# Sharing the per-tile Q-window loads of the main message loop between the SP and Activation DMA queues

A Trainium2 kernel in raw Bass, reviewed for correctness before it was run.

## The reference

~~~python
import numpy as np
import jax
import jax.numpy as jnp
def _softmax(x, axis=-1):
    return jax.nn.softmax(x, axis=axis)
def _gelu(x):
    return jax.nn.gelu(x, approximate=True)
def _silu(x):
    return jax.nn.silu(x)
def _sigmoid(x):
    return jax.nn.sigmoid(x)
def _layernorm(x, axis=-1, eps=1e-05):
    m = jnp.mean(x, axis=axis, keepdims=True)
    v = jnp.var(x, axis=axis, keepdims=True)
    return (x - m) / jnp.sqrt(v + eps)
def _scatter_add(tgt, idx, src, axis=0):
    return tgt.at[idx].add(src)
def _segment_sum(src, seg, n):
    return jax.ops.segment_sum(src, seg, n)
kernel_name = 'mk_gnn_preln_d1_gnn_r8_4cb004'
def setup_inputs(seed: int=0):
    np.random.seed(seed)
    _w = jnp.asarray
    def _rec_inputs():
        import jax
        import jax.numpy as jnp
        _gk = jax.random.key(seed)
        x = -0.0001006 + 1 * jax.random.normal(jax.random.fold_in(_gk, 1), (6250, 96), jnp.float32)
        src = jax.random.randint(jax.random.fold_in(_gk, 2), (100000,), 0, 6250, jnp.int32)
        dst = jnp.minimum((6250 * jax.random.uniform(jax.random.fold_in(_gk, 3), (100000,)) ** 2.0).astype(jnp.int32), 49999)
        _o = jnp.argsort(dst, stable=True)
        src = src[_o]
        dst = dst[_o]
        edge_attr_4 = 0.000714719 + 1.00021 * jax.random.normal(jax.random.fold_in(_gk, 11), (100000, 4), jnp.float32)
        return (x, src, dst, edge_attr_4)
    x, src, dst, edge_attr_4 = _rec_inputs()
    def _L0_gnn_setup():
        import jax, jax.numpy as jnp
        import numpy as np
        EPS = 1e-05
        def _mlp(h, W, b, gamma, beta):
            h = jax.nn.relu(h @ W + b)
            mu = jnp.mean(h, axis=0)
            var = jnp.mean(jnp.square(h - mu), axis=0)
            return gamma * (h - mu) * jax.lax.rsqrt(var + EPS) + beta
        key = jax.random.key(seed)
        ks = jax.random.split(key, 10)
        N, E, C_in, C_out, E_dim = (6250, 100000, 96, 96, 4)
        x = jax.random.normal(ks[0], (N, C_in), dtype=jnp.float32)
        edge_index = jax.random.randint(ks[1], (2, E), 0, N, dtype=jnp.int64)
        edge_attr = jax.random.normal(ks[2], (E, E_dim), dtype=jnp.float32)
        s = lambda fan_in: 1.0 / np.sqrt(fan_in)
        W_node = jax.random.uniform(ks[3], (C_in, C_out), jnp.float32, -s(C_in), s(C_in))
        b_node = jnp.zeros((C_out,), jnp.float32)
        g_node = jnp.ones((C_out,), jnp.float32)
        beta_node = jnp.zeros((C_out,), jnp.float32)
        W_edge = jax.random.uniform(ks[4], (E_dim, C_out), jnp.float32, -s(E_dim), s(E_dim))
        b_edge = jnp.zeros((C_out,), jnp.float32)
        g_edge = jnp.ones((C_out,), jnp.float32)
        beta_edge = jnp.zeros((C_out,), jnp.float32)
        M_in = 2 * C_in + C_out
        W_msg = jax.random.uniform(ks[5], (M_in, C_out), jnp.float32, -s(M_in), s(M_in))
        b_msg = jnp.zeros((C_out,), jnp.float32)
        g_msg = jnp.ones((C_out,), jnp.float32)
        beta_msg = jnp.zeros((C_out,), jnp.float32)
        return dict(x=x, edge_index=edge_index, edge_attr=edge_attr, W_node=W_node, b_node=b_node, g_node=g_node, beta_node=beta_node, W_edge=W_edge, b_edge=b_edge, g_edge=g_edge, beta_edge=beta_edge, W_msg=W_msg, b_msg=b_msg, g_msg=g_msg, beta_msg=beta_msg)
    _L0_gnn_all = _L0_gnn_setup()
    _L0_gnn_in = {k: v for k, v in _L0_gnn_all.items() if k in ('W_node', 'b_node', 'g_node', 'beta_node', 'W_edge', 'b_edge', 'g_edge', 'beta_edge', 'W_msg', 'b_msg', 'g_msg', 'beta_msg')}
    del _L0_gnn_all
    return {'x': x, 'src': src, 'dst': dst, 'edge_attr_4': edge_attr_4, 'L0_gnn_W_node': _L0_gnn_in['W_node'], 'L0_gnn_b_node': _L0_gnn_in['b_node'], 'L0_gnn_g_node': _L0_gnn_in['g_node'], 'L0_gnn_beta_node': _L0_gnn_in['beta_node'], 'L0_gnn_W_edge': _L0_gnn_in['W_edge'], 'L0_gnn_b_edge': _L0_gnn_in['b_edge'], 'L0_gnn_g_edge': _L0_gnn_in['g_edge'], 'L0_gnn_beta_edge': _L0_gnn_in['beta_edge'], 'L0_gnn_W_msg': _L0_gnn_in['W_msg'], 'L0_gnn_b_msg': _L0_gnn_in['b_msg'], 'L0_gnn_g_msg': _L0_gnn_in['g_msg'], 'L0_gnn_beta_msg': _L0_gnn_in['beta_msg']}
def reference(x, src, dst, edge_attr_4, L0_gnn_W_node, L0_gnn_b_node, L0_gnn_g_node, L0_gnn_beta_node, L0_gnn_W_edge, L0_gnn_b_edge, L0_gnn_g_edge, L0_gnn_beta_edge, L0_gnn_W_msg, L0_gnn_b_msg, L0_gnn_g_msg, L0_gnn_beta_msg):
    import jax
    import jax.numpy as jnp
    def _L0_gnn_ref(x, edge_index, edge_attr, W_node, b_node, g_node, beta_node, W_edge, b_edge, g_edge, beta_edge, W_msg, b_msg, g_msg, beta_msg):
        import jax, jax.numpy as jnp
        import numpy as np
        EPS = 1e-05
        def _mlp(h, W, b, gamma, beta):
            h = jax.nn.relu(h @ W + b)
            mu = jnp.mean(h, axis=0)
            var = jnp.mean(jnp.square(h - mu), axis=0)
            return gamma * (h - mu) * jax.lax.rsqrt(var + EPS) + beta
        node_feat = _mlp(x, W_node, b_node, g_node, beta_node)
        edge_feat = _mlp(edge_attr, W_edge, b_edge, g_edge, beta_edge)
        row, col = (edge_index[0], edge_index[1])
        message = jnp.concatenate([x[row], x[col], edge_feat], axis=1)
        message = _mlp(message, W_msg, b_msg, g_msg, beta_msg)
        agg = jax.ops.segment_sum(message, col, num_segments=node_feat.shape[0])
        return agg + node_feat
    edge_index = jnp.stack([src, dst])
    h = jnp.maximum(_layernorm(x, axis=-1), 0.0)
    x = x + _L0_gnn_ref(h, edge_index, edge_attr_4, L0_gnn_W_node, L0_gnn_b_node, L0_gnn_g_node, L0_gnn_beta_node, L0_gnn_W_edge, L0_gnn_b_edge, L0_gnn_g_edge, L0_gnn_beta_edge, L0_gnn_W_msg, L0_gnn_b_msg, L0_gnn_g_msg, L0_gnn_beta_msg)
    return x
_drawn_inputs = setup_inputs
def setup_inputs(seed=0):
    import zlib
    import numpy as np
    out = dict(_drawn_inputs(seed))
    spreads = {'L0_gnn_b_node': (0.0, 0.576),
     'L0_gnn_g_node': (1.0, 0.6),
     'L0_gnn_beta_node': (0.0, 0.8),
     'L0_gnn_b_edge': (0.0, 0.1),
     'L0_gnn_g_edge': (1.0, 0.2),
     'L0_gnn_beta_edge': (0.0, 0.286),
     'L0_gnn_b_msg': (0.0, 0.1),
     'L0_gnn_g_msg': (1.0, 0.2),
     'L0_gnn_beta_msg': (0.0, 0.1)}
    factors = {}
    for name, (base, spread) in spreads.items():
        noise = np.random.default_rng([zlib.crc32(name.encode()), seed]).standard_normal(out[name].shape)
        drawn = base * np.exp(spread * noise) if base else spread * noise
        out[name] = jnp.asarray(drawn.astype(out[name].dtype))
    for name, factor in factors.items():
        out[name] = (out[name] * factor).astype(out[name].dtype)
    return out
~~~

## The kernel before

This version passed the check below.

Parts that the change does not touch are left out, as marked.

~~~python
import concourse.bass as bass
from concourse import mybir
from contextlib import ExitStack
N, E, C, EF = 6250, 100000, 96, 4
P = 128
TILE = P
TPG = 4
GROUP = TPG * TILE
NG = -(-E // GROUP)
NTILES = NG * TPG
LAST_EDGES = E - (NG - 1) * GROUP
LAST_TILES = -(-LAST_EDGES // TILE)
LAST_ROWS = LAST_EDGES - (LAST_TILES - 1) * TILE
EP = NG * GROUP
WIN = 96
NB = -(-(N + WIN) // P)
NP = NB * P
NQ = -(-NB // 4)
EPS = 1e-5
STACK = (("hi", "hi"), ("hi", "mid"), ("hi", "lo"), ("mid", "hi"), ("mid", "mid"), ("lo", "hi"))
EROWS = EF + 1
KROWS = len(STACK) * EROWS
TWIN = 30
REL_T, REL_G = KROWS, KROWS + 3
KX = KROWS + 6
ROWS, ROW_F = EP // 1024, 1024
ROW_LAST = E - (ROWS - 1) * ROW_F
SPLIT_F = EROWS * EP // P
BODY = 4
LOOPS = NG // BODY
RAW = 12
RING = 60
AHEAD = 3
IDX_W = NTILES
LN_CHUNK = 10
RAW_CHUNK = 2
NODE_CHUNK = -(-N // LOOPS)
GEN_WINS = -(-N // WIN)
M1 = C + 1
RAMP_AT = P
WN_AT = RAMP_AT + WIN
BM_AT = WN_AT + 4 * C
VEC_AT = BM_AT + C
HOT_AT = VEC_AT + 7
PACKED = HOT_AT + TWIN + WIN
P1_LOOPS = NG // 8
P1_TAIL = NG % 8 // 2
Q_LOOPS = 3
RAW_LOOPS = 3
P1_PEELED = Q_LOOPS + RAW_LOOPS
MLP_CHUNK = N // (P1_LOOPS + 1)
HW = WIN + C + 1
W_GATHER, W_SCALES, W_DIAG = (8, 4), 9, 2
def graph_layer(nc, x_rows, x_nodes, x_t, src_cols, dst_cols, dst_rows, row_bases, tile_bases, edge_rows, packed, w_edge,
                out_t):
    fp32, bf16, i32 = mybir.dt.float32, mybir.dt.bfloat16, mybir.dt.int32
    ALU, ACT, AX = mybir.AluOpType, mybir.ActivationFunctionType, mybir.AxisListType.X
    p_table = nc.dram_tensor("p_table", (NP, C), fp32, kind="Internal").ap()
    q_table = nc.dram_tensor("q_table", (NP, C), fp32, kind="Internal").ap()
    x_stack = nc.dram_tensor("x_stack", (KX, EP), bf16, kind="Internal").ap()
    with ExitStack() as ctx:
        def sb(name, shape, dt=fp32):
            return ctx.enter_context(nc.sbuf_tensor(name, shape, dt))
        def sem(name):
            return ctx.enter_context(nc.semaphore(name))
# ... lines 66 to 78 left out
        src_idx = sb("src_idx", [P, NTILES], i32)
        bases = sb("bases", [1, NG + NTILES], i32)
        row_base = sb("row_base", [ROWS, 10], i32)
        r_sb = sb("r_sb", [P, 2, 2 * GROUP])
        rel, rel_sq = r_sb[0:ROWS, 0, :], r_sb[0:ROWS, 1, :]
        hm = sb("hm", [P, BODY, TPG, HW])
        rel_out = hm[:, :, :, :].rearrange("p j t w -> p (j t w)").bitcast(bf16)[0:ROWS, 0:6 * ROW_F].rearrange(
            "p (k f) -> p k f", k=6)
        w3q = sb("w3q", [P, BODY, TPG, C])
        dst_i = w3q[:, :, :, :].rearrange("p j t c -> p (j t c)").bitcast(i32)[0:ROWS, 0:ROW_F]
        hot_n = sb("hot_n", [P, 2, GROUP])
        zeros = sb("zeros", [P, NP // 10])
        gram = sb("gram", [M1, M1])
        gen_i = sb("gen_i", [P, TPG], i32)
        far4 = sb("far4", [P, TPG])
        edge_st = sb("edge_st", [C, NG, 6])
        node_st = sb("node_st", [C, P1_LOOPS + 1, 6])
        ln_buf = sb("ln_buf", [P, 2, 6 * (NB + RAW * TPG)])
# ... lines 97 to 117 left out
        pa = ctx.enter_context(nc.psum_tensor("pa", [P, 2, 512], fp32))
        pb = ctx.enter_context(nc.psum_tensor("pb", [P, 2, 512], fp32))
        pc = ctx.enter_context(nc.psum_tensor("pc", [P, 2, 512], fp32))
        pd = ctx.enter_context(nc.psum_tensor("pd", [P, 2, 512], fp32))
        B_NODE, G_NODE, BT_NODE, G_EDGE, BT_EDGE, G_MSG, BT_MSG = range(7)
# ... lines 123 to 140 left out
        h_kept = sem("h_kept")
        p_made = sem("p_made")
        p_kept = sem("p_kept")
        p_stored = sem("p_stored")
        q_made = sem("q_made")
        q_kept = sem("q_kept")
        q_stored = sem("q_stored")
        node_made = sem("node_made")
        node_relu = sem("node_relu")
        node_stat = sem("node_stat")
        split_step = sem("split_step")
        raw_done = [sem(f"raw_done{k}") for k in range(RAW // RAW_CHUNK)]
        agg_zeroed = sem("agg_zeroed")
        stack_stored = sem("stack_stored")
        we_ready = sem("we_ready")
        we_placed = sem("we_placed")
        bad_ready = sem("bad_ready")
        bad_counted = sem("bad_counted")
        flag_ready = sem("flag_ready")
        res_in = sem("res_in")
        sqrt_asked = sem("sqrt_asked")
        sqrt_done = sem("sqrt_done")
        shift_ready = sem("shift_ready")
        shift_made = sem("shift_made")
        p1_x = [sem(f"p1_x{k}") for k in range(4)]
        p1_lin = sem("p1_lin")
        p1_relu = sem("p1_relu")
        p1_stat = sem("p1_stat")
        main_ready = sem("main_ready")
        gather_done = [sem(f"gather_done{k}") for k in range(4)]
        gathered = sem("gathered")
        x_main = [sem(f"x_main{k}") for k in range(2)]
        q_in = [sem(f"q_in{k}") for k in range(4)]
        edge_lin = sem("edge_lin")
        edge_relu = sem("edge_relu")
        hot_lin = sem("hot_lin")
        hot_built = sem("hot_built")
        pre_summed = sem("pre_summed")
        pre_added = sem("pre_added")
        msg_relu = sem("msg_relu")
        win_summed = sem("win_summed")
        win_added = sem("win_added")
        gram_added = sem("gram_added")
        node_added = sem("node_added")
        gen_turn = sem("gen_turn")
        gen_x = sem("gen_x")
        gen_rows = sem("gen_rows")
        gen_claimed = sem("gen_claimed")
        gen_lin = sem("gen_lin")
        gen_relu = sem("gen_relu")
        gen_sum = sem("gen_sum")
        gen_dst = sem("gen_dst")
        gen_pre = sem("gen_pre")
        gen_msg = sem("gen_msg")
        gen_gram = sem("gen_gram")
        gen_hot = sem("gen_hot")
        gen_win = sem("gen_win")
        gen_step = sem("gen_step")
        messages_done = sem("messages_done")
        fold_ready = sem("fold_ready")
        fold_turned = sem("fold_turned")
        diag_kept = sem("diag_kept")
        out_made = sem("out_made")
        out_ready = sem("out_ready")
        out_stored = sem("out_stored")
        N_LN = NB // LN_CHUNK
        N_RAW = RAW // RAW_CHUNK
        N_RAW_EARLY = N_RAW - Q_LOOPS
        def at(i, j):
            return i + j // BODY, j % BODY
        def num(i, j):
            return i * BODY + j
        def exists(i, j):
            return not isinstance(i, int) or 0 <= num(i, j) < NG
        def wait(eng, s, value):
            if not isinstance(value, int) or value > 0:
                eng.wait_ge(s, value)
        def tiles(i, j):
            return LAST_TILES if isinstance(i, int) and num(i, j) == NG - 1 else TPG
        def passes(eng, body):
            body(0)
            with eng.Fori(1, LOOPS - 1) as i:
                body(i)
            body(LOOPS - 1)
        assert MLP_CHUNK * (P1_LOOPS + 1) == N and NQ <= 4 * Q_LOOPS + 1
        assert RAW == 4 * RAW_LOOPS and N_RAW == N_RAW_EARLY + Q_LOOPS
        def p1_passes(eng, body, tail):
# ... lines 228 to 232 left out
        def p1_quads(i, k):
            if not isinstance(i, int) or i >= Q_LOOPS:
                return []
            u = 4 * i + k
            return [q for q in (u, u + 1) if q < NQ and (q == u or u == 4 * Q_LOOPS - 1)]
        def p1_raw_turn(i, k):
            return [NQ + 4 * (i - Q_LOOPS) + k] if isinstance(i, int) and Q_LOOPS <= i < P1_PEELED else []
        def p1_raw_table(i, k):
            return [q for t in p1_raw_turn(i, k) for q in (t - 1, t) if q >= NQ and (q < t or t == NQ + RAW - 1)]
        def p1_raw_ln(i):
            return [N_LN + N_RAW_EARLY + i] if isinstance(i, int) and i < Q_LOOPS else []
        def node_cols(i):
            return min(NODE_CHUNK, N - i * NODE_CHUNK) if isinstance(i, int) else NODE_CHUNK
        def quad(q):
            return min(4, NB - 4 * q) if q < NQ else TPG
        def rows_of(q):
            return zn[:, 4 * q:4 * q + quad(q), :] if q < NQ else raw[:, (q - NQ) * TPG:(q - NQ + 1) * TPG, :]
        def h_of(q):
            return h_t[:, 512 * q:512 * q + 128 * quad(q)] if q < NQ else hot_n[:, q % 2, :]
        def turned(q):
            return pb[0:C, q % 2, 0:128 * quad(q)] if q < NQ else pd[0:C, 1, :]
        def ln_blocks(c):
            if c < N_LN:
# ... lines 256 to 258 left out
        def ln_quads(c):
            if c >= N_LN:
                return range(NQ + (c - N_LN) * RAW_CHUNK, NQ + (c - N_LN + 1) * RAW_CHUNK)
            return [q for q in range(NQ) if c * LN_CHUNK < 4 * q + quad(q) <= (c + 1) * LN_CHUNK]
        def ln_by_act(c):
            return LN_CHUNK // 2 if c < N_LN else 0
# ... lines 265 to 270 left out
        def _(sp):
# ... lines 272 to 281 left out
            sp.dma_start(edge_f, edge_rows).then_inc(edge_in, 16)
            for q in range(NQ):
                sp.wait_ge(p_kept, q + 1)
                sp.dma_start(p_table[512 * q:512 * q + 128 * quad(q), :].rearrange("(b p) c -> p b c", p=P),
# ... lines 286 to 296 left out
            def load_p1(i, units=4):
                for k in range(units):
                    u = i * 4 + k
                    wait(sp, p1_lin, u - 3)
                    sp.dma_start(xs[0:KROWS, k, :], x_stack[0:KROWS, bass.ts(u, 2 * GROUP)]).then_inc(p1_x[k], 16)
                if isinstance(i, int) and 0 < i <= Q_LOOPS:
                    for q in [q for j in range(4) for q in p1_quads(i - 1, j)]:
                        sp.wait_ge(q_kept, q + 1)
                        sp.dma_start(q_table[512 * q:512 * q + 128 * quad(q), :].rearrange("(b p) c -> p b c", p=P),
                                     rows_of(q)).then_inc(q_stored, 16)
            for i in range(P1_PEELED + 1):
                load_p1(i)
            with sp.Fori(P1_PEELED + 1, P1_LOOPS) as i:
                load_p1(i)
            load_p1(P1_LOOPS, P1_TAIL)
            sp.wait_ge(node_made, P1_LOOPS + 1)
            sp.wait_ge(zeroed, 1)
            sp.dma_start(agg[0:C, :].rearrange("c (a b) -> c a b", b=NP // 10),
                         zeros[0:C, :].unsqueeze(1).to_broadcast([C, 10, NP // 10])).then_inc(agg_zeroed, 16)
            sp.dma_start(agg[C:M1, :].rearrange("c (a b) -> c a b", b=NP // 16),
                         zeros[C:M1, 0:NP // 16].unsqueeze(1).to_broadcast([1, 16, NP // 16])).then_inc(agg_zeroed, 16)
            def load_res(i):
                wait(sp, node_added, i)
                n = node_cols(i)
                sp.dma_start(res[:, 0:n], x_t[:, bass.ds(i * NODE_CHUNK, n)]).then_inc(res_in, 16)
            sp.wait_ge(p1_lin, NG // 2)
            sp.wait_ge(q_stored, 16 * NQ)
            sp.wait_ge(rel_stored, 16 * 6)
            sp.wait_ge(main_ready, 1)
            sp.wait_ge(flag_ready, 1)
            outside = sp.value_load(flag[0:1, 0:1], min_val=0, max_val=2 * P)
            with sp.If(outside < 1):
                for g in range(NG):
                    i, j = at(0, g)
                    if g % 2 == 0:
                        wait(sp, hot_lin, g - 2)
                        sp.dma_start(xs[0:KX, j // 2, :], x_stack[:, g * GROUP:(g + 2) * GROUP]).then_inc(
                            x_main[j // 2], 16)
                        _, at_node = nc.values_load_multi_w_load_instructions(
                            bases[0:1, NG + g * TPG:NG + (g + 2) * TPG], [mybir.EngineType.SP], min_val=0,
                            max_val=N - 1,
                            skip_runtime_bounds_check_because="a node of an edge, below N by the kind of input")
                    wait(sp, pre_summed, g - 3)
                    for t in range(tiles(0, g)):
                        sp.dma_start(w3q[M1:M1 + TWIN, j, t, :],
                                     q_table[bass.ds(at_node[g % 2 * TPG + t], TWIN), :]).then_inc(q_in[j], 16)
                    if j == BODY - 1:
                        load_res(i)
            with sp.Else():
                with sp.Fori(0, NG) as g:
                    sp.wait_ge(gen_turn, g + 1)
                    sp.dma_start(xs[0:KX, 0, 0:GROUP], x_stack[:, bass.ds(g * GROUP, GROUP)]).then_inc(gen_x, 16)
                    sp.dma_start(gen_i[:, :], dst_cols[:, bass.ds(g * TPG, TPG)]).then_inc(gen_dst, 16)
                    sp.dma_start(src_idx[:, 0:TPG], src_cols[:, bass.ds(g * TPG, TPG)]).then_inc(gen_dst, 16)
                passes(sp, load_res)
            for q in range(NQ):
                sp.wait_ge(out_ready, q + 1)
                sp.dma_start(out_t[:, 512 * q:512 * q + nodes(q)], node_t[:, 512 * q:512 * q + nodes(q)]).then_inc(
                    out_stored, 16)
            sp.wait_ge(out_stored, 16 * NQ)
        @block.gpsimd
        def _(pool):
            def gather(g, table, done):
                for t in range(tiles(0, g)):
                    tile = g * TPG + t
                    row_gather(tile % (RING * TPG), table, src_idx[:, tile:tile + 1], done)
            def row_gather(tile, table, idx, done):
                nc.gpsimd.indirect_dma_start(
                    out=ring[:, tile * C:(tile + 1) * C], out_offset=None, in_=table,
                    in_offset=bass.IndirectOffsetOnAxis(ap=idx, axis=0)).then_inc(done, 16)
            pool.wait_ge(src_first, 16)
            for g in range(RAW):
                gather(g, x_rows, raw_done[g // RAW_CHUNK])
            pool.sem_inc(gathered, RAW)
            pool.wait_ge(src_in, 16)
            pool.wait_ge(p_stored, 16 * NQ)
            pool.wait_ge(flag_ready, 1)
            outside = pool.value_load(flag[0:1, 0:1], min_val=0, max_val=2 * P)
            with pool.If(outside < 1):
                for g in range(RAW, NG + AHEAD):
                    if g < NG:
                        if g == node_slot:
                            pool.wait_ge(q_stored, 16 * NQ)
                        if g == splits_slot:
                            pool.wait_ge(stack_stored, 16 * len(STACK))
                        wait(pool, pre_added, g + 1 - RING)
                        gather(g, p_table, gather_done[g % 4])
                    h = g - AHEAD
                    if h >= RAW:
                        pool.wait_ge(gather_done[h % 4], 64 * ((h - RAW) // 4) + 16 * tiles(0, h))
                        pool.sem_inc(gathered, 1)
            with pool.Else():
                pool.wait_ge(q_stored, 16 * NQ)
                pool.wait_ge(p_kept, NQ + RAW)
                with pool.Fori(0, NG) as g:
                    pool.wait_ge(gen_turn, g + 1)
                    pool.wait_ge(gen_dst, g * 32 + 32)
                    pool.sem_inc(gen_claimed, 1)
                    for t in range(TPG):
                        row_gather(t, p_table, src_idx[:, t:t + 1], gen_rows)
                        row_gather(TPG + t, q_table, gen_i[:, t:t + 1], gen_rows)
        @block.scalar
        def _(act):
# ... lines 400 to 403 left out
            act.dma_start(row_base[:, :], row_bases).then_inc(dst_in, 16)
            act.dma_start(bases[:, :], tile_bases).then_inc(dst_in, 16)
            def keep_h(q):
                act.wait_ge(z_turned, q + 1)
# ... lines 408 to 414 left out
            def keep_quads(c):
                for q in ln_quads(c):
                    keep_h(q)
                    if q > 0:
                        keep_p(q - 1)
                if q == NQ - 1:
                    keep_p(q)
            def ln_root(c):
# ... lines 423 to 447 left out
            for k, (_, part) in enumerate(STACK):
                act.dma_start(we_stack[k * EROWS:(k + 1) * EROWS, 0:M1],
                              we_split[:, ("hi", "mid", "lo").index(part), :]).then_inc(we_placed, 16)
            act.wait_ge(p_stored, 16 * NQ)
            act.wait_ge(split_step, 5)
            def p1_unit(i, k):
                u = i * 4 + k
                act.wait_ge(p1_lin, u + 1)
                wait(act, p1_stat, u - 1)
                nc.scalar.activation(r_sb[0:C, k % 2, :], (pa, pb)[k % 2][0:C, :, :].rearrange("c a b -> c (a b)"),
                                     ACT.Relu).then_inc(p1_relu, 1)
# ... lines 459 to 467 left out
                    nc.scalar.copy(rows_of(q).rearrange("p b c -> p (b c)"),
                                   pc[:, q % 2, 0:C * quad(q)]).then_inc(q_kept, 1)
            def p1_body(i, units=4):
                for k in range(units):
                    p1_unit(i, k)
                act.wait_ge(node_made, i + 1)
                nc.scalar.activation(node_t[:, bass.ds(i * MLP_CHUNK, MLP_CHUNK)], pd[0:C, 0, 0:MLP_CHUNK], ACT.Relu,
                                     bias=vec[:, B_NODE:B_NODE + 1]).then_inc(node_relu, 1)
            p1_passes(act, p1_body, lambda i: p1_body(i, P1_TAIL))
            act.wait_ge(sqrt_asked, 1)
            nc.scalar.sqrt(sc[:, 4:6], sc[:, 2:4]).then_inc(sqrt_done, 1)
            act.wait_ge(flag_ready, 1)
            outside = act.value_load(flag[0:1, 0:1], min_val=0, max_val=2 * P)
            act.wait_ge(main_ready, 1)
            with act.If(outside < 1):
                def keep_edges(i, j):
                    i, j = at(i, j)
                    if not exists(i, j):
                        return
                    g, n = num(i, j), tiles(i, j) * TILE
                    act.wait_ge(edge_lin, g + 1)
                    wait(act, pre_summed, g - 1)
                    nc.scalar.activation(r_sb[:, j % 2, 0:n], pa[:, j % 2, 0:n], ACT.Relu).then_inc(edge_relu, 1)
                def keep_messages(i, j):
                    i, j = at(i, j)
                    if not exists(i, j):
                        return
                    g, n = num(i, j), tiles(i, j)
                    wait(act, win_summed, g - 3)
                    act.wait_ge(pre_added, g + 1)
                    nc.scalar.activation(hm[:, j, 0:n, WIN:WIN + C],
                                         pc[:, j % 2, 0:n * C].rearrange("p (t c) -> p t c", c=C),
                                         ACT.Relu).then_inc(msg_relu, 1)
                keep_edges(0, 0)
                keep_edges(0, 1)
                keep_messages(0, 0)
                def fast(i):
                    for j in range(BODY):
                        keep_edges(i, j + 2)
                        keep_messages(i, j + 1)
                passes(act, fast)
            with act.Else():
                with act.Fori(0, NG) as g:
                    act.wait_ge(gen_lin, g + 1)
                    nc.scalar.activation(r_sb[0:M1, 0, 0:GROUP], pa[0:M1, 0, :], ACT.Relu).then_inc(gen_relu, 1)
                    act.wait_ge(gen_pre, g + 1)
                    nc.scalar.activation(hm[:, 0, :, WIN:WIN + C],
                                         pc[:, 0, 0:TPG * C].rearrange("p (t c) -> p t c", c=C),
                                         ACT.Relu).then_inc(gen_msg, 1)
            act.wait_ge(sqrt_asked, 2)
            nc.scalar.sqrt(sc[:, 12:13], sc[:, 11:12]).then_inc(sqrt_done, 1)
        @block.tensor
        def _(pe):
            pe.wait_ge(consts_in, 16)
            def turn(q):
                chunk = max(c for c in range(N_LN + N_RAW) if q in ln_quads(c))
                pe.wait_ge(z_ready, chunk + 1)
                if ln_by_act(chunk):
                    pe.wait_ge(z_by_act, chunk + 1)
                wait(pe, h_kept, q - 1 if q < NQ else q)
                for b in range(quad(q)):
                    last = nc.tensor.transpose(turned(q)[:, 128 * b:128 * b + 128], rows_of(q)[:, b, :], ident[:, :])
                last.then_inc(z_turned, 1)
            def table(q, w, made):
                for b in range(quad(q)):
                    last = nc.tensor.matmul(pc[:, q % 2, C * b:C * b + C], h_of(q)[:, 128 * b:128 * b + 128], w[:, :],
                                            start=True, stop=True)
                last.then_inc(made, 1)
            turn(0)
            pe.wait_ge(h_zeroed, 16)
            for q in range(NQ):
                if q + 1 < NQ:
                    turn(q + 1)
                pe.wait_ge(h_kept, q + 1)
                wait(pe, p_kept, q - 1)
                table(q, w1, p_made)
                if q == NQ - 1:
                    pe.wait_ge(bad_ready, 1)
                    nc.tensor.matmul(pd[0:1, 0, 0:4], ones[:, :], bad[:, 4:8], start=True,
                                     stop=True).then_inc(bad_counted, 1)
            pe.wait_ge(p_kept, NQ)
            pe.wait_ge(we_placed, 16 * len(STACK))
            def p1_unit(i, k):
                u = i * 4 + k
                pe.wait_ge(p1_x[k], i * 16 + 16)
                wait(pe, p1_relu, u - 1)
                for half in range(2):
                    last = nc.tensor.matmul((pa, pb)[k % 2][0:M1, half, :], we_stack[:, 0:M1],
# ... lines 556 to 559 left out
                for q in p1_raw_table(i, k):
                    pe.wait_ge(h_kept, q + 1)
                    pe.wait_ge(p_kept, q - 1)
                    pe.wait_ge(q_kept, NQ)
                    table(q, w1, p_made)
                for q in p1_quads(i, k):
                    wait(pe, q_kept, q - 1)
                    table(q, w2, q_made)
            def p1_body(i, units=4):
                for k in range(units):
                    p1_unit(i, k)
                wait(pe, node_relu, i)
                nc.tensor.matmul(pd[0:C, 0, 0:MLP_CHUNK], wn, h_t[:, bass.ds(i * MLP_CHUNK, MLP_CHUNK)],
                                 start=True, stop=True).then_inc(node_made, 1)
            p1_passes(pe, p1_body, lambda i: p1_body(i, P1_TAIL))
            pe.wait_ge(shift_ready, 1)
            nc.tensor.matmul(pd[0:M1, 0, 0:C], t_col[:, :], w3[:, :], start=True, stop=True).then_inc(shift_made, 1)
            def keep_clock(n):
                for _ in range(n):
                    nc.tensor.matmul(pa[:, 1, :], ident_b[:, :], xs[:, 1, 0:GROUP], start=True, stop=True)
            pe.wait_ge(flag_ready, 1)
            outside = pe.value_load(flag[0:1, 0:1], min_val=0, max_val=2 * P)
            pe.wait_ge(main_ready, 1)
            with pe.If(outside < 1):
                def edges(i, j):
                    i, j = at(i, j)
                    if not exists(i, j):
                        return
                    g, n = num(i, j), tiles(i, j)
                    if j % 2 == 0:
                        pe.wait_ge(x_main[j // 2], i * 16 + 16)
                    wait(pe, edge_relu, g - 1)
                    nc.tensor.matmul(pa[:, j % 2, 0:n * TILE], we_stack[:, :],
                                     xs[:, j // 2, j % 2 * GROUP:j % 2 * GROUP + n * TILE],
                                     start=True, stop=True).then_inc(edge_lin, 1)
                    wait(pe, hot_built, g - 1)
                    for t in range(n):
                        at_edge = j % 2 * GROUP + t * TILE
                        last = nc.tensor.matmul(pb[:, j % 2, t * WIN:(t + 1) * WIN],
                                                xs[:, j // 2, at_edge:at_edge + TILE], hot_coef[:, :],
                                                start=True, stop=True)
                    last.then_inc(hot_lin, 1)
                def products(i, j):
                    i, j = at(i, j)
                    if not exists(i, j):
                        return
                    g, n = num(i, j), tiles(i, j)
                    pe.wait_ge(edge_relu, g + 1)
                    pe.wait_ge(q_in[j], i * (16 * TPG) + 16 * n)
                    wait(pe, msg_relu, g - 1)
                    for t in range(n):
                        last = nc.tensor.matmul(pc[:, j % 2, t * C:(t + 1) * C], r_sb[:, j % 2, t * TILE:(t + 1) * TILE],
                                                w3q[:, j, t, :], start=True, stop=True)
                    last.then_inc(pre_summed, 1)
                def window_sum(i, j):
                    g, n = num(i, j), tiles(i, j)
                    pe.wait_ge(msg_relu, g + 1)
                    wait(pe, win_added, g - 1)
                    pe.wait_ge(hot_built, g + 1)
                    for t in range(n):
                        last = nc.tensor.matmul(pd[0:M1, j % 2, 0:HW], hm[:, j, t, WIN:HW], hm[:, j, t, :],
                                                start=(t == 0), stop=(t == n - 1))
                    last.then_inc(win_summed, 1)
                edges(0, 0)
                edges(0, 1)
                products(0, 0)
                def fast(i):
                    for j in range(BODY):
                        edges(i, j + 2)
                        products(i, j + 1)
                        if isinstance(i, int) and num(i, j) >= NG - 2:
                            keep_clock(W_GATHER[num(i, j) - (NG - 2)])
                        window_sum(i, j)
                passes(pe, fast)
            with pe.Else():
                with pe.Fori(0, NG) as g:
                    pe.wait_ge(gen_turn, g + 1)
                    pe.wait_ge(gen_x, g * 16 + 16)
                    nc.tensor.matmul(pa[0:M1, 0, :], we_stack[:, 0:M1], xs[:, 0, 0:GROUP],
                                     start=True, stop=True).then_inc(gen_lin, 1)
                    pe.wait_ge(gen_relu, g + 1)
                    for t in range(TPG):
                        last = nc.tensor.matmul(pc[:, 0, t * C:(t + 1) * C], r_sb[0:M1, 0, t * TILE:(t + 1) * TILE],
                                                w3q[0:M1, 0, 0, :], start=True, stop=True)
                    last.then_inc(gen_sum, 1)
                    pe.wait_ge(gen_msg, g + 1)
# ... lines 646 to 660 left out
            pe.wait_ge(messages_done, 1)
            for q in range(NQ):
                wait(pe, out_ready, q - 3)
                nc.tensor.matmul(out_bank(q), s_diag[:, :], agg[:, 512 * q:512 * q + nodes(q)],
                                 start=True, stop=True).then_inc(out_made, 1)
        @block.vector
        def _(dve):
# ... lines 668 to 672 left out
            V = nc.vector
# ... lines 674 to 727 left out
            V.tensor_copy(we_split[:, 2, :], we5[:, :]).then_inc(we_ready, 1)
            V.tensor_copy(we_stack[0:KX, M1:M1 + TWIN], pk[0:KX, HOT_AT:HOT_AT + TWIN])
            V.tensor_copy(hot_coef[0:KX, :], pk[0:KX, HOT_AT + TWIN:HOT_AT + TWIN + WIN])
            dve.wait_ge(dst_in, 48)
            for k, (at_base, n_base, window) in enumerate(((0, 8, TWIN), (8, 2, WIN))):
                steps_f = ROW_F // n_base
                link(V.tensor_tensor(rel.rearrange("p (b f) -> p b f", b=n_base),
# ... lines 735 to 748 left out
            dve.sem_inc(rel_ready, 1)
            V.memset(w3q[:, :, :, :], 0.0)
            dve.wait_ge(bad_counted, 1)
            V.tensor_reduce(flag[0:1, 0:1], pd[0:1, 0, 0:4], AX, ALU.max).then_inc(flag_ready, 1)
# ... lines 753 to 758 left out
            def p1_body(i, units=4):
                for k in range(units):
                    u = i * 4 + k
                    dve.wait_ge(p1_relu, u + 1)
                    for half in range(2):
                        n = LAST_EDGES if isinstance(i, int) and 2 * u + half == NG - 1 else GROUP
                        last = V.bn_stats(edge_st[:, bass.ds(u * 2 + half, 1), :].rearrange("c a s -> c (a s)"),
                                          r_sb[0:C, k % 2, half * GROUP:half * GROUP + n])
                    last.then_inc(p1_stat, 1)
# ... lines 768 to 772 left out
                dve.wait_ge(node_relu, i + 1)
                V.bn_stats(node_st[:, bass.ds(i, 1), :].rearrange("c a s -> c (a s)"),
                           node_t[:, bass.ds(i * MLP_CHUNK, MLP_CHUNK)]).then_inc(node_stat, 1)
            p1_passes(dve, p1_body, lambda i: p1_body(i, P1_TAIL))
            dve.wait_ge(node_stat, P1_LOOPS + 1)
            V.bn_aggr(sc[:, 6:8], node_st[:, :, :].rearrange("c q s -> c (q s)"))
            dve.wait_ge(p1_stat, NG // 2)
            link(V.bn_aggr(sc[:, 0:2], edge_st[:, :, :].rearrange("c g s -> c (g s)")))
            V.tensor_scalar(sc[:, 2:3], sc[:, 1:2], EPS, None, ALU.add)
# ... lines 782 to 785 left out
            link(V.tensor_tensor(sc[:, 10:11], sc[:, 5:6], vec[:, G_NODE:G_NODE + 1], ALU.mult))
            V.tensor_scalar(w3q[0:C, :, :, :].rearrange("p j t c -> p (j t) c"),
                            w3.unsqueeze(1).to_broadcast([C, BODY * TPG, C]), sc[:, 8:9], None, ALU.mult)
            V.tensor_tensor(sc[:, 9:10], sc[:, 0:1], sc[:, 8:9], ALU.mult)
            link(V.tensor_tensor(sc[:, 13:14], sc[:, 6:7], sc[:, 10:11], ALU.mult))
# ... lines 791 to 796 left out
            V.memset(hm[:, :, :, HW - 1:HW], 1.0)
            dve.wait_ge(p_kept, NQ + RAW)
            dve.wait_ge(shift_made, 1)
            V.tensor_tensor(w3q[C:M1, :, :, :].rearrange("p j t c -> p (j t) c"),
                            pd[C:M1, 0, 0:C].unsqueeze(1).to_broadcast([1, BODY * TPG, C]),
                            bm_row[C:M1, :].unsqueeze(1).to_broadcast([1, BODY * TPG, C]),
                            ALU.add).then_inc(main_ready, 1)
# ... lines 804 to 810 left out
            with dve.If(outside < 1):
                def build_hot(i, j):
# ... lines 813 to 816 left out
                    dve.wait_ge(hot_lin, g + 1)
                    wait(dve, win_summed, g - 3)
                    V.tensor_scalar(hm[:, j, 0:n, 0:WIN], pb[:, j % 2, 0:n * WIN].rearrange("p (t w) -> p t w", w=WIN),
                                    0.0, None, ALU.max).then_inc(hot_built, 1)
                def add_gathered(i, j):
# ... lines 822 to 824 left out
                    g, n = num(i, j), tiles(i, j) * C
                    dve.wait_ge(pre_summed, g + 1)
                    dve.wait_ge(gathered, g + 1)
                    V.tensor_tensor(pc[:, j % 2, 0:n], pc[:, j % 2, 0:n],
                                    ring[:, bass.ds((g % RING) * (TPG * C), n)], ALU.add).then_inc(pre_added, 1)
                def add_sums(i, j, base):
                    g, n = num(i, j), tiles(i, j)
                    dve.wait_ge(win_summed, g + 1)
                    wait(dve, gram_added, g)
                    V.tensor_tensor(gram[:, :], gram[:, :], pd[0:M1, j % 2, WIN:HW], ALU.add).then_inc(gram_added, 1)
                    wait(dve, win_added, g)
                    V.tensor_tensor(agg[:, bass.ds(base, WIN)], agg[:, bass.ds(base, WIN)], pd[0:M1, j % 2, 0:WIN],
                                    ALU.add).then_inc(win_added, 1)
# ... lines 838 to 848 left out
                passes(dve, fast)
                dve.wait_ge(gram_added, NG)
                dve.wait_ge(win_added, NG)
                dve.sem_inc(messages_done, 1)
            with dve.Else():
                dve.wait_ge(src_in, 16)
                dve.sem_inc(gen_turn, 1)
                with dve.Fori(0, NG) as g:
# ... lines 857 to 877 left out
                    V.memset(flag[0:1, 0:1], 0).then_inc(gen_turn, 1)
                dve.wait_ge(gen_turn, NG + 1)
                passes(dve, add_node)
                dve.sem_inc(messages_done, 1)
# ... lines 882 to 903 left out
def kernel(**inputs):
# ... lines 905 to 959 left out
    for name in list(arrays):
        a = arrays["in_" + name] = _np.ascontiguousarray(arrays.pop(name))
        args.append(nc.dram_tensor("in_" + name, a.shape, _mybir.dt.from_np(a.dtype), kind="ExternalInput").ap())
    args.append(nc.dram_tensor("out_t", (C, N), _mybir.dt.float32, kind="ExternalOutput").ap())
# ... lines 964 to 967 left out
~~~

## The change

In the fast path every group of four edge tiles needs four small loads of `q_table` windows into rows `M1:M1+TWIN` of `w3q`, and all of them were issued from SP. The change leaves tiles 0 and 1 of each group on SP and issues tiles 2 and 3 from the Activation engine, which reads the tile bases into its own registers. The Activation loads run up to four groups ahead and count on a new semaphore set, `q_by_act`. The tensor engine waits for both halves before it multiplies, and the aim is to halve the time SP spends issuing these transfers.

~~~diff
--- before.py
+++ after.py
@@ -170,8 +170,9 @@
         gather_done = [sem(f"gather_done{k}") for k in range(4)]
         gathered = sem("gathered")
         x_main = [sem(f"x_main{k}") for k in range(2)]
         q_in = [sem(f"q_in{k}") for k in range(4)]
+        q_by_act = [sem(f"q_by_act{k}") for k in range(4)]
         edge_lin = sem("edge_lin")
         edge_relu = sem("edge_relu")
         hot_lin = sem("hot_lin")
         hot_built = sem("hot_built")
@@ -336,9 +337,9 @@
                             bases[0:1, NG + g * TPG:NG + (g + 2) * TPG], [mybir.EngineType.SP], min_val=0,
                             max_val=N - 1,
                             skip_runtime_bounds_check_because="a node of an edge, below N by the kind of input")
                     wait(sp, pre_summed, g - 3)
-                    for t in range(tiles(0, g)):
+                    for t in range(2):
                         sp.dma_start(w3q[M1:M1 + TWIN, j, t, :],
                                      q_table[bass.ds(at_node[g % 2 * TPG + t], TWIN), :]).then_inc(q_in[j], 16)
                     if j == BODY - 1:
                         load_res(i)
@@ -497,15 +498,31 @@
                     act.wait_ge(pre_added, g + 1)
                     nc.scalar.activation(hm[:, j, 0:n, WIN:WIN + C],
                                          pc[:, j % 2, 0:n * C].rearrange("p (t c) -> p t c", c=C),
                                          ACT.Relu).then_inc(msg_relu, 1)
+                def load_q(i, j):
+                    i, j = at(i, j)
+                    if not exists(i, j):
+                        return
+                    g = num(i, j)
+                    wait(act, pre_summed, g - 3)
+                    _, at_node = nc.values_load_multi_w_load_instructions(
+                        bases[0:1, bass.ds(g * TPG + NG + 2, 2)], [mybir.EngineType.Activation], min_val=0, max_val=N - 1,
+                        skip_runtime_bounds_check_because="a node of an edge, below N by the kind of input")
+                    for t in range(2, TPG):
+                        act.dma_start(w3q[M1:M1 + TWIN, j, t, :],
+                                      q_table[bass.ds(at_node[t - 2], TWIN), :]).then_inc(q_by_act[j], 16)
+                act.wait_ge(q_stored, 16 * NQ)
+                for g in range(BODY):
+                    load_q(0, g)
                 keep_edges(0, 0)
                 keep_edges(0, 1)
                 keep_messages(0, 0)
                 def fast(i):
                     for j in range(BODY):
                         keep_edges(i, j + 2)
                         keep_messages(i, j + 1)
+                        load_q(i, j + BODY)
                 passes(act, fast)
             with act.Else():
                 with act.Fori(0, NG) as g:
                     act.wait_ge(gen_lin, g + 1)
@@ -604,9 +621,10 @@
                     if not exists(i, j):
                         return
                     g, n = num(i, j), tiles(i, j)
                     pe.wait_ge(edge_relu, g + 1)
-                    pe.wait_ge(q_in[j], i * (16 * TPG) + 16 * n)
+                    pe.wait_ge(q_in[j], i * 32 + 32)
+                    pe.wait_ge(q_by_act[j], i * 32 + 32)
                     wait(pe, msg_relu, g - 1)
                     for t in range(n):
                         last = nc.tensor.matmul(pc[:, j % 2, t * C:(t + 1) * C], r_sb[:, j % 2, t * TILE:(t + 1) * TILE],
                                                 w3q[:, j, t, :], start=True, stop=True)
~~~

## The check

The check is the build for the chip, then a run in the instruction-level simulator with its race detector on. The run must end, and the outputs must be finite and agree with the reference within bounds. The ways it can end:

A. it passes
B. a data race: two accesses to the same memory (SBUF, PSUM or DRAM) that nothing orders, a PSUM bank conflict among them
C. a semaphore race: a wait that different increments can meet, or an increment or clear that is not ordered with a wait and can change what the wait sees
D. deadlock or hang: instructions wait on each other for ever, whether the build finds the cycle, the simulator stops, or the run times out
E. NaN or inf turns up in an output or on the way
F. wrong values: finite, but they differ from the reference by more than the check allows
G. a read of memory that was never written or still holds another tile's data, or an access out of bounds
H. the build refuses the kernel: no space, an operand or instruction that the hardware rules do not allow, or a check of the builder such as low-precision accumulation
I. the chip stops the program with an error

## The review, before the run

**Sizes.** NG = 196, LOOPS = 49, BODY = 4, NTILES = 784. The last group, 195, holds 160 edges, so `tiles(0, 195)` is 2. The drawn `dst` is sorted and advances about 16 nodes per tile at most, so the `outside < 1` branch is the one expected to run.

**Semaphore counts.**
- SP now issues `for t in range(2)` for every group, the last included, so `q_in[j]` rises by 32 per trip.
- ACT issues `for t in range(2, TPG)`, so `q_by_act[j]` also rises by 32 per trip.
- `products` waits for `i * 32 + 32` on both. At g = 195 (i = 48, j = 3) that is 1568, and each side has issued 49 × 2 × 16 = 1568. The old special case for a short last group is no longer needed, because ACT issues both loads there too.

**Coverage of groups on ACT.**
- The prologue loads groups 0..3, and `body(0)` loads 4..7 through `load_q(i, j + BODY)`.
- The `Fori` runs i = 1..47 and loads 8..195.
- At i = 48, `at` gives 49 and `exists` rejects 196..199. No group is missed or loaded twice.

**Reuse of `w3q[M1:M1+TWIN, j, t, :]`.** The slot of group g was last read by the products of g − 4. `wait(act, pre_summed, g - 3)` requires that group's last matmul to be complete. SP keeps its own identical wait. SP and ACT write different t, so their writes are disjoint.

**Ambiguous waits.** Two transfers share `q_by_act[j]`, but PE needs the full 32 from both. The next pair on the same j is issued only after `pre_summed`, which follows PE's wait for the previous pair. An early increment cannot satisfy an older wait. This is the Trainium skill's one-semaphore-per-in-flight-slot rule from "DMA: Bandwidth & Descriptors".

**First writes into `w3q`.** DVE uses `w3q` as `dst_i`, clears it with `V.memset(w3q[:, :, :, :], 0.0)`, and later raises `flag_ready` and `main_ready`. ACT waits for both before its branch. DVE's own later writes touch partitions 0..96, while the loads touch 97..126.

**Reads by ACT.**
- `bases` was loaded under `dst_in`. DVE waits for 48 there before raising `main_ready`, so ACT is ordered through DVE.
- `q_table` was stored by SP. The new `act.wait_ge(q_stored, 16 * NQ)` covers all 13 stores, and SP issues them before its own branch without needing ACT's main loop.

**Deadlock.** At step g, ACT runs `keep_messages` for g + 1, which waits for `pre_added` ≥ g + 2. That already implies `pre_summed` ≥ g + 2. The following `load_q` for g + 4 needs only g + 1, so it adds no blocking edge. PE's products for g + 1 need loads that ACT issued at step g − 3 or in the prologue. The cycle is open.

**Bounds.** The base slice starts at `g * TPG + NG + 2`. For g = 195 it covers 978..979 of 980 entries. With a base of at most 6249, the window ends at row 6279 of NP = 6400, and all 6400 rows of `q_table` are stored.

**Doubtful places.**
- ACT now uses the bases of the two padding tiles of group 195, which no transfer used before. The code that fills them is not shown. SP already loaded those values under the same `max_val=N - 1`, and the general path gathers `q_table` with padded destinations, so a valid row is likely. The loaded data is never multiplied, because `products` runs n = 2 there.
- The register loads now sit inside a `Fori` on Activation with a dynamic slice. This place deserves the least trust. Each body holds only eight values, and SP cycles through far more, so running out of registers is unlikely. Plain DMAs from ACT are allowed and already used in this kernel.

**Numerics and PSUM.** No arithmetic, bank or operand layout changes. `pa`, `pb`, `pc` and `pd` keep their previous waits.

Chances: A 88%, B 3%, C 2%, D 2%, E 0.5%, F 1%, G 1.5%, H 2%, I 0%.

Forecast: A

## The result

The version passed the check. It also gave the right result on a Trainium2 chip.

## An earlier try

An earlier version of this change failed with a semaphore race:

~~~text
SemaphoreRace: PE (I-8859) waits for semaphore $169 q_in3 >= 3104, which can be met by SP (I-4352) (incremented it to 3088), SP (I-4357) (incremented it to 3104) and also by Activation (I-7988) (incremented it to 3120), Activation (I-7993) (incremented it to 3136): on hardware the wait may pass after either.
~~~

From that version to this one:

~~~diff
--- before.py
+++ after.py
@@ -165,18 +165,19 @@
         p1_x = [sem(f"p1_x{k}") for k in range(4)]
         p1_lin = sem("p1_lin")
         p1_relu = sem("p1_relu")
         p1_stat = sem("p1_stat")
         main_ready = sem("main_ready")
         gather_done = [sem(f"gather_done{k}") for k in range(4)]
         gathered = sem("gathered")
         x_main = [sem(f"x_main{k}") for k in range(2)]
         q_in = [sem(f"q_in{k}") for k in range(4)]
+        q_by_act = [sem(f"q_by_act{k}") for k in range(4)]
         edge_lin = sem("edge_lin")
         edge_relu = sem("edge_relu")
         hot_lin = sem("hot_lin")
         hot_built = sem("hot_built")
         pre_summed = sem("pre_summed")
         pre_added = sem("pre_added")
         msg_relu = sem("msg_relu")
         win_summed = sem("win_summed")
         win_added = sem("win_added")
@@ -501,21 +502,21 @@
                 def load_q(i, j):
                     i, j = at(i, j)
                     if not exists(i, j):
                         return
                     g = num(i, j)
                     wait(act, pre_summed, g - 3)
                     _, at_node = nc.values_load_multi_w_load_instructions(
                         bases[0:1, bass.ds(g * TPG + NG + 2, 2)], [mybir.EngineType.Activation], min_val=0, max_val=N - 1,
                         skip_runtime_bounds_check_because="a node of an edge, below N by the kind of input")
-                    for t in range(2, tiles(i, j)):
+                    for t in range(2, TPG):
                         act.dma_start(w3q[M1:M1 + TWIN, j, t, :],
-                                      q_table[bass.ds(at_node[t - 2], TWIN), :]).then_inc(q_in[j], 16)
+                                      q_table[bass.ds(at_node[t - 2], TWIN), :]).then_inc(q_by_act[j], 16)
                 act.wait_ge(q_stored, 16 * NQ)
                 for g in range(BODY):
                     load_q(0, g)
                 keep_edges(0, 0)
                 keep_edges(0, 1)
                 keep_messages(0, 0)
                 def fast(i):
                     for j in range(BODY):
                         keep_edges(i, j + 2)
@@ -615,19 +616,20 @@
                                                 xs[:, j // 2, at_edge:at_edge + TILE], hot_coef[:, :],
                                                 start=True, stop=True)
                     last.then_inc(hot_lin, 1)
                 def products(i, j):
                     i, j = at(i, j)
                     if not exists(i, j):
                         return
                     g, n = num(i, j), tiles(i, j)
                     pe.wait_ge(edge_relu, g + 1)
-                    pe.wait_ge(q_in[j], i * (16 * TPG) + 16 * n)
+                    pe.wait_ge(q_in[j], i * 32 + 32)
+                    pe.wait_ge(q_by_act[j], i * 32 + 32)
                     wait(pe, msg_relu, g - 1)
                     for t in range(n):
                         last = nc.tensor.matmul(pc[:, j % 2, t * C:(t + 1) * C], r_sb[:, j % 2, t * TILE:(t + 1) * TILE],
                                                 w3q[:, j, t, :], start=True, stop=True)
                     last.then_inc(pre_summed, 1)
                 def window_sum(i, j):
                     g, n = num(i, j), tiles(i, j)
                     pe.wait_ge(msg_relu, g + 1)
                     wait(pe, win_added, g - 1)
~~~

## Which parts matter

Each of these was run through the same check:

- the change without its part at lines 608 to 608 (from `pe.wait_ge(q_in[j], i * (16 * TPG) + 16 * n)`) of the kernel before: deadlocked ("DeadlockException: Deadlock detected! / simulate(): machine quiescent with 22 timeline(s) still parked — deadlock: /   core 0 I-10167: parked on SemWait { wait: SyncWait { sync_type: semaphore, id: 178, ant_name: Some("pre_summed"), wait_mode: sem_ge_imm, wait_value: Some(1), wait_reg: None }, receive_overhead_ns: 0 }")

## Why

**One count per issuing engine, waited for in full.** This is what the earlier try decides. There both engines raised `q_in[j]` and PE waited for `i * (16 * TPG) + 16 * n`.

For groups of four tiles that wait needed all four loads. For group 195 (i = 48, j = 3, n = 2) it was 48·64 + 32 = 3104.

ACT nevertheless issued two loads there. Its loads for group 195 come from trip i = 47 of the `Fori`, where `at` gives a symbolic `i` + 1. `tiles` shortens only under `isinstance(i, int)`, so `range(2, tiles(i, j))` still meant tiles 2 and 3.

From 3072, four increments followed and the wait needed any two. The tool names them: SP to 3088 and 3104, "and also by Activation", to 3120 and 3136. On hardware PE could have passed on ACT's pair with tiles 0 and 1 not yet landed.

The passing version separates the counts. `pe.wait_ge(q_in[j], i * 32 + 32)` and `pe.wait_ge(q_by_act[j], i * 32 + 32)` each ask for 1568 at group 195. Each engine has issued 49 · 32 = 1568 by then, so no subset can satisfy either wait.

Writing `range(2, TPG)` issues the same number of loads as before. What it changes is that the code now says so.

**The PE wait must shrink with SP's share.** The run without the part at line 608 shows this.
- On PE, `products(0, 0)` comes before any later products. The old line makes it wait for `q_in[0]` ≥ 64.
- On SP, the loads of group 0 raise `q_in[0]` to 32. The next raise belongs to group 4, and in code order it stands after `wait(sp, pre_summed, g - 3)`, which asks for 1.
- `pre_summed` is first raised at the end of `products(0, 0)`. PE therefore waits for SP's group 4 loads, and SP waits for PE's group 0.

The message shows a party parked on `pre_summed` at value 1. SP at group 4 and DVE's `add_gathered` for group 0 both wait for that value, and the message does not say which one it lists.

**Slot reuse in `w3q`.** SP writes t = 0, 1 and ACT writes t = 2, 3, so they never overlap. Before group g is loaded, `wait(act, pre_summed, g - 3)` requires the products of group g − 4 to be done.

After the prologue, `keep_messages` also gives this order, since its `pre_added` wait implies a higher `pre_summed`. Dropping the explicit wait might therefore go unnoticed (not run).

**Reading `q_table`.** `act.wait_ge(q_stored, 16 * NQ)` stands before the first `load_q`. It covers all 13 of SP's stores.

**Coverage.** The prologue loads groups 0..3, `body(0)` loads 4..7, and trips 1..47 load 8..195. At i = 48 `exists` rejects 196 and above. Without the prologue PE's first wait on `q_by_act[0]` would never be met, because ACT's next load on j = 0 stands behind `keep_messages(0, 0)` (not run).

**Not settled.** No timing is shown, so the gain is unknown. The `Else` path is unchanged. The two failing runs stopped on `q_in3` and `pre_summed`, which belong to the fast path alone, so those runs took the fast branch; nothing shown says whether the check also ran the other. The code that fills the padding tiles' bases is left out. The pass shows only that those two unused loads did no harm.

## On a chip

This version also gave the right result on a Trainium2 chip. One thing that a good run leaves open is timing: the Trainium skill's page "DMA: Bandwidth & Descriptors" says completion is not FIFO per issuing engine, so the order in which SP's and ACT's loads land can vary. The code does not depend on that order, because PE waits for the full count of each and the next pair on the same j is issued only after `pre_summed` shows that PE has passed that wait.

## The review in hindsight

The review was right. The deciding step was the count at group 195: 1568 waited for and 1568 issued on each of `q_in[3]` and `q_by_act[3]`, together with "PE needs the full 32 from both". That excludes the ambiguity which sank the earlier try.

Its ranking of risk was not borne out: it named the register loads inside the `Fori` as the place of least trust, and they gave no trouble. The earlier try failed at the short last group, which the review counted correctly here.

It said the old special case "is no longer needed, because ACT issues both loads there too". That is true. It also saw that the `Fori` loads up to group 195, and it had no need to ask what `tiles` returns there, since `load_q` as reviewed does not call it. Under a symbolic `i`, `tiles` returns `TPG` whatever the group, which explains why in the earlier try a wait scaled by n = 2 met loads that had not been shortened.

## What to carry to other kernels

When one engine's loads are split between two issuing engines, check that every wait asks for all that has been issued on its semaphore so far, and that no later load can raise that semaphore before the wait is met; a semaphore for each engine makes this easier to count. A wait that needs only some of the outstanding increments can be met by the wrong engine's.
Check the short last trip on both sides: a helper that shortens only for a Python integer does nothing when the same group is reached from a loop with a symbolic index.
When a producer's share shrinks, recompute the consumer's wait value in the same edit. A stale, larger value deadlocks once the producer's next increment stands behind the consumer.
